# A change to a kernel

A Trainium2 kernel in raw Bass. Each change is traced through the code before it is run; then its result is given, and at the end why.

## The inputs

From the reference program:

~~~python
kernel_name = 'mk_adaln_d1_jaxref_r4_0bc225'
~~~

The reference program's inputs, by name, type and shape:

~~~text
L0_attn_x: float32 [8, 2048, 256]
L0_attn_w_qkv: float32 [256, 1536]
L0_attn_b_qkv: float32 [1536]
L0_attn_w_fc: float32 [512, 256]
L0_attn_b_fc: float32 [256]
L0_attn_gamma: float32 [256]
L0_attn_beta: float32 [256]
L0_ffn_W_r: float32 [256, 256]
L0_ffn_W_k: float32 [256, 256]
L0_ffn_W_v: float32 [256, 256]
L0_ffn_mu_r: float32 [256]
L0_ffn_mu_k: float32 [256]
L0_c: float32 [8, 256]
L0_wmod: float32 [256, 1536]
~~~

## The kernel

This version passes the check below. Parts that the changes do not touch are left out, as marked.

~~~python
from contextlib import ExitStack
import concourse.bass as bass
from concourse import mybir
F32 = mybir.dt.float32
ALU = mybir.AluOpType
ACT = mybir.ActivationFunctionType
AX = mybir.AxisListType.X
P = 128
def adaln_block(nc, x, w_qkv, b_qkv, w_fc, b_fc, gamma, beta, w_r, w_k, w_v, mu_r, mu_k, c, wmod, out):
    B, L, D = x.shape
    HD = w_fc.shape[0]
    DX = 64
    H = HD // DX
    KD = D // P
    NP = H // 2
    CT = 512
    CH = L // CT
    NT = CT // P
    LAST = D - 1
    QK = 2 * HD
    SM_SCALE = float(DX) ** -0.5
    EPS_LN, EPS_ATT = 1e-5, 1e-6
    assert (KD, NP, NT, CH) == (2, 4, 4, 4)
    x_v = x.rearrange("b (j t p) d -> b j p t d", p=P, t=NT)
    out_v = out.rearrange("b (j t p) d -> b j p t d", p=P, t=NT)
    with ExitStack() as ctx:
        def sb(name, shape):
            return ctx.enter_context(nc.sbuf_tensor(name, shape, F32))
        def bank(name):
            return ctx.enter_context(nc.psum_tensor(name, [P, 512], F32))
        def sem(name):
            return ctx.enter_context(nc.semaphore(name))
        gram = bank("gram")
        tr = [bank(f"tr{h}") for h in range(KD)]
        att = [bank(f"att{q}") for q in range(2)]
        work = [bank(f"work{w}") for w in range(3)]
# ... lines 37 to 43 stand in the diff
        wfc_c = sb("wfc_c", [P, NP, D])
        w_ffn_t = sb("w_ffn_t", [P, 3, KD, D])
        mu_col = sb("mu_col", [P, 2, KD])
        wv_t = sb("wv_t", [P, NP, D])
# ... lines 48 to 51 left out
        vb_col = sb("vb_col", [P, NP, B])
        col8 = sb("col8", [B, 2])
        fc_mean = sb("fc_mean", [P, NP])
# ... lines 55 to 58 left out
        wvf = sb("wvf", [P, KD, D])
# ... lines 60 to 62 left out
        wqk_aug = sb("wqk_aug", [P, KD, QK])
        wv_mod = sb("wv_mod", [P, NP, D])
        wv_aug = sb("wv_aug", [P, NP, D])
        res_d = sb("res_d", [P, KD, D])
        res = sb("res", [P, KD, D])
        g_sb = sb("g_sb", [P, KD, D])
        gq = sb("gq", [P, KD, HD])
        s_max = sb("s_max", [P, NP])
        s_dif = sb("s_dif", [P, NP, DX])
        s_exp = sb("s_exp", [P, NP, DX])
        s_sum = sb("s_sum", [P, NP])
        s_inv = sb("s_inv", [P, NP])
        attn = sb("attn", [P, NP, P])
        pv_t = sb("pv_t", [P, NP, D])
        m_sb = sb("m_sb", [P, KD, D])
        x_in = sb("x_in", [P, CH, NT, D])
        xb = sb("xb", [P, CH, NT, D])
        z = sb("z", [P, 2, NT, D])
        z_t = sb("z_t", [P, CH, KD, CT])
        st_a = sb("st_a", [P, CH, NT, 6])
        ag_a = sb("ag_a", [P, CH, 8, NT])
# ... lines 84 to 88 left out
        x2 = sb("x2", [P, CH, NT, D])
        st_2 = sb("st_2", [P, 2, NT, 6])
        ag_2 = sb("ag_2", [P, 2, 8, NT])
        z2 = sb("z2", [P, NT, D])
# ... lines 93 to 95 left out
        k_act = sb("k_act", [P, KD, CT])
        th_r = sb("th_r", [P, NT, D])
        y = sb("y", [P, 2, NT, D])
        dif = t_buf[:].rearrange("p t d -> p (t d)").rearrange("p (k n) -> p k n", k=KD)
        wmod_sb = x2[:, 0:3].rearrange("p j t d -> p (j t d)").rearrange("p (k n) -> p k n", k=KD)
# ... lines 101 to 106 left out
        bqk8 = z2[0:B].rearrange("p t d -> p (t d)")
        c_sb, gamma8, beta8, bfc8 = (t_buf[0:B, n] for n in range(4))
        ident_ready = sem("ident_ready")
        const_ready = sem("const_ready")
# ... lines 111 to 133 left out
        now_ready = sem("now_ready")
        prep_step = sem("prep_step")
        qk_ready = sem("qk_ready")
# ... lines 137 to 142 stand in the diff
        score_done = sem("score_done")
        sm_step = sem("sm_step")
        s_dif_ready = sem("s_dif_ready")
# ... lines 146 to 148 left out
        pv_ready = sem("pv_ready")
        m_done = sem("m_done")
        m_ready = sem("m_ready")
# ... lines 152 to 161 left out
        ve_o_done = sem("ve_o_done")
        rs_o_ready = sem("rs_o_ready")
        t_done = sem("t_done")
# ... lines 165 to 170 stand in the diff
        h2_ready = sem("h2_ready")
        dif_done = sem("dif_done")
        xk_ready = sem("xk_ready")
        xr_ready = sem("xr_ready")
        k_done = sem("k_done")
        k_pos_ready = sem("k_pos_ready")
        k_act_ready = sem("k_act_ready")
        r_done = sem("r_done")
        th_ready = sem("th_ready")
        o_done = sem("o_done")
        ro_ready = sem("ro_ready")
        y_ready = sem("y_ready")
        y_stored = [sem(f"y_stored{s}") for s in range(2)]
        def wait_past(eng, semaphore, count):
            if not isinstance(count, int) or count > 0:
                eng.wait_ge(semaphore, count)
        block = ctx.enter_context(nc.Block())
        @block.sync
        def _(sp):
            def load_x(b, j):
                sp.dma_start(x_in[:, j], x_v[b, j]).then_inc(x_loaded[j], 16)
            def load_rows(b):
                src = scratch[b, 0:4 * D].partition_broadcast(P)
                sp.dma_start(rows[:].rearrange("p r d -> p (r d)"), src).then_inc(rows_loaded, 16)
                sp.dma_start(wqk_aug[P - 1:P, KD - 1, :], scratch[b, 4 * D:4 * D + QK].unsqueeze(0)).then_inc(edge_loaded, 16)
# ... lines 196 to 200 left out
            def next_rows(b):
                sp.wait_ge(xb_ready, CH * b)
                sp.wait_ge(now_ready, b)
                sp.wait_ge(m_ready, b)
# ... lines 205 to 239 left out
        @block.gpsimd
        def _(pool):
            def build_constants():
                nc.gpsimd.memset(ident[:], 0.0).then_inc(pool_step, 1)
# ... lines 244 to 246 left out
                nc.gpsimd.affine_select(out=ident[:], in_=ident[:], compare_op=ALU.not_equal, fill=1.0, base=0,
                                        pattern=[[-1, P]], channel_multiplier=1).then_inc(ident_ready, 1)
                nc.gpsimd.affine_select(out=ident_c[:], in_=ident_c[:], compare_op=ALU.not_equal, fill=1.0 - 1.0 / D,
# ... lines 250 to 262 stand in the diff
                nc.gpsimd.tensor_tensor(ag[:, 1], st[:, :, 1], st[:, :, 4], ALU.subtract)
                nc.gpsimd.tensor_tensor(ag[:, 2], st[:, :, 2], st[:, :, 5], ALU.add).then_inc(ag_step, 1)
                pool.wait_ge(ag_step, 4 * i + 1)
                nc.gpsimd.tensor_tensor(ag[:, 3], ag[:, 0], half[:], ALU.mult)
                nc.gpsimd.tensor_tensor(ag[:, 4], ag[:, 1], ag[:, 1], ALU.mult)
                nc.gpsimd.tensor_scalar(ag[:, 5], ag[:, 2], 1.0 / D, eps, ALU.mult, ALU.add).then_inc(ag_step, 1)
                pool.wait_ge(ag_step, 4 * i + 2)
                nc.gpsimd.tensor_tensor(ag[:, 4], ag[:, 4], quarter[:], ALU.mult).then_inc(ag_step, 1)
                pool.wait_ge(ag_step, 4 * i + 3)
                nc.gpsimd.tensor_tensor(ag[:, 6], ag[:, 4], ag[:, 5], ALU.add).then_inc(ag_step, 1)
                pool.wait_ge(ag_step, 4 * i + 4)
                nc.gpsimd.tensor_tensor(ag[:, 7], ag[:, 6], neg_half[:], ALU.pow).then_inc(ready, 1)
# ... lines 275 to 281 stand in the diff
                nc.gpsimd.tensor_tensor(ve_o[:, s], ssq[:, s], eps_att[:], ALU.add).then_inc(ve_o_done, 1)
                pool.wait_ge(ve_o_done, i + 1)
                nc.gpsimd.tensor_tensor(rs_o[:, s], ve_o[:, s], neg_half[:], ALU.pow).then_inc(rs_o_ready, 1)
            def make_xb(b, j, first=False):
                pool.wait_ge(x_loaded[j], 16 * (b + 1))
                pool.wait_ge(rows_loaded, 16 * (b + 1))
                if not first:
                    pool.wait_ge(x2_ready, CH * (b - 1) + j + 1)
                nc.gpsimd.tensor_tensor(xb[:, j], x_in[:, j], rows[:, 2].unsqueeze(1).to_broadcast([P, NT, D]),
                                        ALU.add).then_inc(xb_ready, 1)
            def prep_wv(b):
                pool.wait_ge(rows_loaded, 16 * (b + 1))
                wait_past(pool, m_ready, b)
                nc.gpsimd.tensor_tensor(wv_mod[:], wv_t[:], rows[:, 0].unsqueeze(1).to_broadcast([P, NP, D]),
                                        ALU.mult).then_inc(wv_step, 1)
                pool.wait_ge(wv_step, b + 1)
# ... lines 298 to 345 stand in the diff
            pool.wait_ge(w_copied, 5)
            pool.wait_ge(vb_ready, 1)
            prep_wv(0)
            for j in range(CH):
                make_xb(0, j, first=True)
# ... lines 351 to 354 left out
        @block.scalar
        def _(act):
            def load_weights():
# ... lines 358 to 363 left out
                with nc.allow_non_contiguous_dma(reason="three short vectors onto partitions"):
                    act.dma_start(bv_col[:], b_qkv[QK:3 * HD].rearrange("(n p) -> p n", p=P)).then_inc(small_loaded, 16)
                    act.dma_start(mu_col[:, 0], mu_r.rearrange("(k p) -> p k", p=P)).then_inc(small_loaded, 16)
                    act.dma_start(mu_col[:, 1], mu_k.rearrange("(k p) -> p k", p=P)).then_inc(small_loaded, 16)
                act.dma_start(wfc_c[:], w_fc.rearrange("(n p) d -> p n d", p=P)).then_inc(wfc_loaded, 16)
            def setup():
                act.wait_ge(c_turned, 1)
                nc.scalar.activation(th_c[:], work[0][:, 0:KD * B], ACT.Tanh, scale=0.5).then_inc(c_tanh, 1)
                for n, (dst, src) in enumerate([
                        (wv_t[:, 0:2], gram), (wv_t[:, 2:4], att[0]),
                        (w_ffn_t[:, 0], work[0]), (w_ffn_t[:, 1], work[1]), (w_ffn_t[:, 2], work[2])]):
                    act.wait_ge(w_turned, n + 1)
                    nc.scalar.activation(dst.rearrange("p a d -> p (a d)"), src[:], ACT.Copy).then_inc(w_copied, 1)
            def copy_z_t(b, j):
                i = CH * b + j
                for h in range(KD):
                    act.wait_ge(z_turned, 2 * i + h + 1)
# ... lines 381 to 398 stand in the diff
                for t in range(NT):
                    if t % 2 == 0:
                        act.wait_ge(att_done, 2 * i + t // 2 + 1)
                    sq = nc.scalar.activation(sq_junk[:, t], att[t // 2][:, (t % 2) * D:(t % 2 + 1) * D], ACT.Square,
                                              scale=float(D) ** -0.5, accum_out=ssq[:, s, t:t + 1])
                sq.then_inc(ssq_ready, 1)
            def copy_h2(b, j):
                i = CH * b + j
                for h in range(KD):
# ... lines 408 to 424 stand in the diff
                    squares(b, j)
                    if j:
                        copy_h2(b, j - 1)
                    if not last:
# ... lines 429 to 444 stand in the diff
            setup()
# ... lines 446 to 451 stand in the diff
            row_steps(0, False)
            with act.Fori(1, B - 1) as b:
                row_steps(b, False)
            row_steps(B - 1, True)
        @block.vector
        def _(dve):
            def setup():
                dve.wait_ge(c_tanh, 1)
                nc.vector.scalar_tensor_tensor(silu_u[:], th_c[:], 1.0, work[0][:, 0:KD * B], ALU.add,
                                               ALU.mult).then_inc(row8_step, 1)
                dve.wait_ge(row8_step, 1)
                nc.vector.tensor_scalar(silu[:], silu_u[:], 0.5, None, ALU.mult).then_inc(silu_ready, 1)
# ... lines 464 to 466 left out
                for m, add in enumerate((0.0, 1.0, 0.0, 1.0)):
                    ins = nc.vector.tensor_scalar(flat[:, m * w:(m + 1) * w], att[0][:, m * w:(m + 1) * w], add, None, ALU.add)
                ins.then_inc(mod_col_ready, 1)
                dve.wait_ge(small_loaded, 16 * 8)
                nc.vector.tensor_scalar(row8[:, 0:D], work[0][0:B, D:2 * D], 1.0, None, ALU.add)
                steps = 1
                for n, src in enumerate((work[1][0:B, 0:D], work[2][0:B, D:2 * D])):
                    size, sign = tmp8[:, 2 * n], tmp8[:, 2 * n + 1]
                    nc.vector.tensor_scalar(sign, src, -1.0, None, ALU.mult).then_inc(row8_step, 1)
# ... lines 476 to 478 left out
                    nc.vector.tensor_scalar(sign, src, 0.0, 2.0, ALU.is_ge, ALU.mult).then_inc(row8_step, 1)
                    nc.vector.tensor_scalar(size, size, 0.25, None, ALU.max).then_inc(row8_step, 1)
                    dve.wait_ge(row8_step, steps + 4)
                    nc.vector.scalar_tensor_tensor(size, sign, -1.0, size, ALU.add, ALU.mult).then_inc(row8_step, 1)
                    dve.wait_ge(row8_step, steps + 5)
                    steps += 5
                nc.vector.tensor_tensor(row8[:, D:2 * D], tmp8[:, 0], gamma8, ALU.mult)
                nc.vector.tensor_tensor(row8[:, 2 * D:3 * D], tmp8[:, 0], beta8, ALU.mult)
                nc.vector.tensor_scalar(row8[:, 3 * D:4 * D], tmp8[:, 2], 0.5, None, ALU.mult)
                e = 4 * D + QK
                nc.vector.scalar_tensor_tensor(row8[:, e:e + D], work[0][0:B, 0:D], 0.0, bfc8, ALU.add, ALU.add,
                                               accum_out=col8[:, 0:1]).then_inc(row8_step, 1)
                dve.wait_ge(row8_step, steps + 1)
                nc.vector.tensor_scalar(col8[:, 1:2], col8[:, 0:1], 1.0 / D, None, ALU.mult).then_inc(row8_step, 1)
                dve.wait_ge(row8_step, steps + 2)
                nc.vector.tensor_scalar(row8[:, e:e + D], row8[:, e:e + D], col8[:, 1:2], None,
                                        ALU.subtract).then_inc(row8_step, 1)
# ... lines 496 to 500 left out
                for p in range(NP):
                    ins = nc.vector.tensor_scalar(vb_col[:, p], att[1][:, p * B:(p + 1) * B], bv_col[:, p:p + 1], None, ALU.add)
                ins.then_inc(vb_ready, 1)
                dve.wait_ge(wfc_loaded, 16)
                nc.vector.tensor_reduce(fc_mean[:], wfc_c[:], AX, ALU.add).then_inc(fc_step, 1)
                dve.wait_ge(fc_step, 1)
                nc.vector.tensor_scalar(fc_mean[:], fc_mean[:], 1.0 / D, None, ALU.mult).then_inc(fc_step, 1)
                dve.wait_ge(fc_step, 2)
                for p in range(NP):
                    ins = nc.vector.tensor_scalar(wfc_c[:, p], wfc_c[:, p], fc_mean[:, p:p + 1], None, ALU.subtract)
                ins.then_inc(fc_ready, 1)
            def stats_a(b, j):
                i = CH * b + j
                dve.wait_ge(x_loaded[j], 16 * (b + 1))
                for t in range(NT):
                    ins = nc.vector.bn_stats(st_a[:, j, t], x_in[:, j, t])
                ins.then_inc(st_a_done, 1)
            def make_z(b, j, first=False):
                i = CH * b + j
                dve.wait_ge(rs_a_ready, i + 1)
                if not (first and j < 2):
                    dve.wait_ge(z_turned, 2 * (i - 2) + 2)
                for t in range(NT):
                    ins = nc.vector.tensor_scalar(z[:, j % 2, t, 0:LAST], x_in[:, j, t, 0:LAST], ag_a[:, j, 3, t:t + 1],
                                                  ag_a[:, j, 7, t:t + 1], ALU.subtract, ALU.mult)
                ins.then_inc(z_ready, 1)
            def make_x2(b, j):
                i, s = CH * b + j, j % 2
                wait_past(dve, xr_ready, i)
                dve.wait_ge(rs_o_ready, i + 1)
                for t in range(NT):
                    ins = nc.vector.scalar_tensor_tensor(t_buf[:, t], att[t // 2][:, (t % 2) * D:(t % 2 + 1) * D],
                                                         rs_o[:, s, t:t + 1], g_row[:], ALU.mult, ALU.mult)
                ins.then_inc(t_done, 1)
                dve.wait_ge(t_done, i + 1)
                dve.wait_ge(xb_ready, i + 1)
                nc.vector.tensor_tensor(x2[:, j], t_buf[:], xb[:, j], ALU.add).then_inc(x2_ready, 1)
            def stats_2(b, j):
                i, s = CH * b + j, j % 2
                dve.wait_ge(x2_ready, i + 1)
# ... lines 541 to 553 stand in the diff
                prev = h2t[:, :, j * CT:(j + 1) * CT]
                nc.vector.tensor_tensor(dif, h2t[:, :, 1 + j * CT:1 + (j + 1) * CT], prev, ALU.subtract).then_inc(dif_done, 1)
                dve.wait_ge(dif_done, i + 1)
                for n, (dst, ready) in enumerate(((xk, xk_ready), (xr, xr_ready))):
                    for h in range(KD):
# ... lines 559 to 565 stand in the diff
                for q in range(2):
# ... lines 567 to 573 stand in the diff
                nc.vector.tensor_tensor(wvf[:], w_ffn_t[:, 2], rows[:, 3].unsqueeze(1).to_broadcast([P, KD, D]),
                                        ALU.mult).then_inc(now_ready, 1)
                dve.wait_ge(now_ready, b + 1)
            def prep_qk(b):
                dve.wait_ge(rows_loaded, 16 * (b + 1))
                nc.vector.tensor_scalar(neg_d[:], rows[:, 0, LAST:D], -1.0, None, ALU.mult).then_inc(prep_step, 1)
                nc.vector.tensor_copy(d_now[:], mod_col[:, 2:4, b]).then_inc(prep_step, 1)
                dve.wait_ge(prep_step, 4 * b + 2)
                nc.vector.tensor_scalar(wqk_l[:], wqk_last[:], neg_d[:], None, ALU.mult).then_inc(prep_step, 1)
                for k in range(KD):
                    ins = nc.vector.tensor_scalar(res_d[:, k], ident_c[:, k], d_now[:, k:k + 1], None, ALU.mult)
                ins.then_inc(prep_step, 1)
                dve.wait_ge(prep_step, 4 * b + 4)
                for k in range(KD):
                    n = P if k < KD - 1 else P - 1
                    nc.vector.scalar_tensor_tensor(wqk_aug[0:n, k], wqkv_sb[0:n, k, 0:QK], d_now[0:n, k:k + 1],
                                                   wqk_l[0:n], ALU.mult, ALU.add)
                    ins = nc.vector.scalar_tensor_tensor(res[0:n, k], last_c[0:n], neg_d[0:n], res_d[0:n, k],
                                                         ALU.mult, ALU.add)
                ins.then_inc(qk_ready, 1)
            def softmax_dif(b):
# ... lines 595 to 606 stand in the diff
            def softmax_norm(b):
                dve.wait_ge(exp_done, b + 1)
                nc.vector.tensor_reduce(s_sum[:], s_exp[:], AX, ALU.add).then_inc(sm_step, 1)
# ... lines 610 to 612 left out
                for g in range(2):
                    lo = g * DX
                    ins = nc.vector.tensor_tensor(attn[lo:lo + DX, :, lo:lo + DX], s_exp[lo:lo + DX],
                                                  s_inv[lo:lo + DX].unsqueeze(2).to_broadcast([DX, NP, DX]), ALU.mult)
                ins.then_inc(attn_ready, 1)
# ... lines 618 to 672 stand in the diff
            stats_a(0, 1)
            make_z(0, 0, first=True)
            stats_a(0, 2)
            make_z(0, 1, first=True)
            stats_a(0, 3)
            prep_qk(0)
            make_z(0, 2, first=True)
            make_z(0, 3, first=True)
# ... lines 681 to 687 left out
        @block.tensor
        def _(pe):
            mm = nc.tensor.matmul
            def setup():
                pe.wait_ge(ident_ready, 1)
                pe.wait_ge(c_loaded, 16)
                for k in range(KD):
                    ins = nc.tensor.transpose(work[0][:, k * B:(k + 1) * B], c_sb[:, k * P:(k + 1) * P], ident[0:B, 0:B])
# ... lines 696 to 698 left out
                for n in range(3):
                    for k in range(KD):
                        mm(work[n][0:B, :], silu[:, k * B:(k + 1) * B], wmod_sb[:, k, n * 512:(n + 1) * 512],
                           start=(k == 0), stop=(k == KD - 1))
                for n, m in enumerate((0, 1, 2, 3, 6, 7, 8, 9)):
                    for k in range(KD):
                        ins = mm(att[0][:, n * B:(n + 1) * B], wmod_sb[:, k, m * P:(m + 1) * P], silu[:, k * B:(k + 1) * B],
# ... lines 706 to 709 left out
                for g in range(2):
                    for k in range(KD):
                        mm(tr[g][0:B, :], mod_col[:, k, :], wqkv_sb[:, k, g * HD:(g + 1) * HD],
                           start=(k == 0), stop=(k == KD - 1))
                for p in range(NP):
                    for k in range(KD):
                        ins = mm(att[1][:, p * B:(p + 1) * B], wqkv_sb[:, k, QK + p * P:QK + (p + 1) * P], mod_col[:, k, :],
                                 start=(k == 0), stop=(k == KD - 1))
                ins.then_inc(bias_done, 1)
                for g, dst in enumerate((gram, att[0])):
                    for n in range(2):
                        p = 2 * g + n
                        for k in range(KD):
                            ins = nc.tensor.transpose(dst[:, n * D + k * P:n * D + (k + 1) * P],
                                                      wqkv_sb[:, k, QK + p * P:QK + (p + 1) * P], ident[:])
# ... lines 725 to 727 left out
                for n in range(3):
                    for ch in range(KD):
                        for dh in range(KD):
                            ins = nc.tensor.transpose(work[n][:, ch * D + dh * P:ch * D + (dh + 1) * P],
                                                      w_ffn[:, n, dh, ch * P:(ch + 1) * P], ident[:])
                    ins.then_inc(w_turned, 1)
            def gram_and_turn(b, j, first=False):
# ... lines 735 to 744 stand in the diff
                    ins.then_inc(gram_done, 1)
                if first:
                    if j:
# ... lines 748 to 750 left out
                for h in range(KD):
                    for t in range(NT):
                        ins = nc.tensor.transpose(tr[h][:, t * P:(t + 1) * P], z[:, j % 2, t, h * P:(h + 1) * P], ident[:])
                    ins.then_inc(z_turned, 1)
            def attention(b, j):
                i = CH * b + j
                pe.wait_ge(m_ready, b + 1)
                pe.wait_ge(z_t_ready, 2 * i + 2)
                wait_past(pe, t_done, i)
                for q in range(2):
                    for t in (2 * q, 2 * q + 1):
                        for k in range(KD):
                            ins = mm(att[q][:, (t % 2) * D:(t % 2 + 1) * D], z_t[:, j, k, t * P:(t + 1) * P], m_sb[:, k],
                                     start=(k == 0), stop=(k == KD - 1))
                    ins.then_inc(att_done, 1)
            def turn_z2(b, j, last):
                i = CH * b + j
                pe.wait_ge(z2_ready, i + 1)
                if not last:
                    pe.wait_ge(z_t_ready, 2 * (i + CH) + 2)
                else:
                    wait_past(pe, h2_ready, 2 * i)
                for h in range(KD):
# ... lines 774 to 790 stand in the diff
                pe.wait_ge(xr_ready, i + 1)
                for q in range(2):
                    if q == 0:
                        wait_past(pe, ro_ready, 2 * i)
                    else:
                        pe.wait_ge(k_pos_ready, 2 * i + 1)
                    for t in (2 * q, 2 * q + 1):
                        for ch in range(KD):
# ... lines 799 to 854 stand in the diff
                for j in range(CH):
                    attention(b, j)
                    if j:
# ... lines 858 to 886 stand in the diff
            with pe.Fori(1, B - 1) as b:
                row_steps(b, False)
# ... lines 889 to 907 left out
~~~

## The check

Each version is built for the chip and then run in the instruction-level simulator with its race detector on. The run must end, and the outputs must be finite and agree with the reference within bounds. A version can fail by a data race, a semaphore race, a deadlock, NaN or inf, wrong values, a read of memory that it has not written, or a refusal by the build. The simulator fills memory that was never written with NaN and refuses most reads of bytes that still belong to an earlier tile.

## Change 1, to the kernel above

~~~diff
--- before.py
+++ after.py
@@ -37,7 +37,8 @@
         ident = sb("ident", [P, P])
         ident_c = sb("ident_c", [P, KD, D])
         last_c = sb("last_c", [P, D])
-        neg_half, half, quarter, eps_att = (sb(n, [P, NT]) for n in ("neg_half", "half", "quarter", "eps_att"))
+        neg_half, half, quarter, minus_one, eps_att = (
+            sb(n, [P, NT]) for n in ("neg_half", "half", "quarter", "minus_one", "eps_att"))
         wqkv_sb = sb("wqkv_sb", [P, KD, 3 * HD])
         wqk_last = sb("wqk_last", [P, QK])
         bv_col = sb("bv_col", [P, NP])
@@ -137,6 +138,8 @@
         wv_step = sem("wv_step")
         wv_ready = sem("wv_ready")
         gram_done = sem("gram_done")
+        g_up_ready = sem("g_up_ready")
+        gram_turned = sem("gram_turned")
         g_ready = sem("g_ready")
         gq_done = sem("gq_done")
         gq_ready = sem("gq_ready")
@@ -165,6 +168,7 @@
         x2_ready = sem("x2_ready")
         st_2_done = sem("st_2_done")
         ag_2_step = sem("ag_2_step")
+        rs_2_step = sem("rs_2_step")
         rs_2_ready = sem("rs_2_ready")
         z2_ready = sem("z2_ready")
         z2_turned = sem("z2_turned")
@@ -250,13 +254,14 @@
                                         base=0, pattern=[[P, KD], [-1, D]], channel_multiplier=1).then_inc(const_ready, 1)
                 nc.gpsimd.memset(last_c[:, LAST:D], 1.0 - 1.0 / D).then_inc(const_ready, 1)
                 nc.gpsimd.memset(half[:], 0.5).then_inc(const_ready, 1)
+                nc.gpsimd.memset(minus_one[:], -1.0).then_inc(const_ready, 1)
                 nc.gpsimd.memset(quarter[:], 0.25).then_inc(const_ready, 1)
                 nc.gpsimd.memset(eps_att[:], EPS_ATT).then_inc(const_ready, 1)
                 nc.gpsimd.memset(neg_half[:], -0.5).then_inc(const_ready, 1)
                 nc.gpsimd.memset(attn[:], 0.0).then_inc(const_ready, 1)
                 nc.gpsimd.memset(h2t[:, :, 0:1], 0.0).then_inc(const_ready, 1)
                 nc.gpsimd.memset(z[:, :, :, LAST:D], 1.0).then_inc(const_ready, 1)
-                pool.wait_ge(const_ready, 9)
+                pool.wait_ge(const_ready, 10)
             def layernorm_factors(i, st, ag, st_done, ag_step, ready, eps):
                 pool.wait_ge(st_done, i + 1)
                 nc.gpsimd.tensor_tensor(ag[:, 0], st[:, :, 1], st[:, :, 4], ALU.add)
@@ -275,7 +280,11 @@
             def rstd_a(b, j):
                 layernorm_factors(CH * b + j, st_a[:, j], ag_a[:, j], st_a_done, ag_a_step, rs_a_ready, EPS_LN)
             def rstd_2(b, j):
-                layernorm_factors(CH * b + j, st_2[:, j % 2], ag_2[:, j % 2], st_2_done, ag_2_step, rs_2_ready, EPS_LN)
+                i, ag = CH * b + j, ag_2[:, j % 2]
+                layernorm_factors(i, st_2[:, j % 2], ag, st_2_done, ag_2_step, rs_2_step, EPS_LN)
+                nc.gpsimd.tensor_tensor(ag[:, 0], ag[:, 3], minus_one[:], ALU.mult).then_inc(rs_2_step, 1)
+                pool.wait_ge(rs_2_step, 2 * i + 2)
+                nc.gpsimd.tensor_tensor(ag[:, 1], ag[:, 0], ag[:, 7], ALU.mult).then_inc(rs_2_ready, 1)
             def rstd_o(b, j):
                 i, s = CH * b + j, j % 2
                 pool.wait_ge(ssq_ready, i + 1)
@@ -298,48 +307,28 @@
                 nc.gpsimd.tensor_tensor(wv_aug[:, :, 0:LAST], wv_mod[:, :, 0:LAST],
                                         wv_mod[:, :, LAST:D].to_broadcast([P, NP, LAST]), ALU.subtract)
                 nc.gpsimd.tensor_copy(wv_aug[:, :, LAST], vb_col[:, :, b]).then_inc(wv_ready, 1)
-            def square_k(b, j):
-                i = CH * b + j
-                pool.wait_ge(k_pos_ready, 2 * i + 2)
-                nc.gpsimd.tensor_tensor(k_act[:], k_act[:], k_act[:], ALU.mult).then_inc(k_act_ready, 1)
             def add_y(b, j):
                 i, s = CH * b + j, j % 2
                 pool.wait_ge(ro_ready, 2 * i + 2)
                 nc.gpsimd.tensor_tensor(y[:, s], y[:, s], x2[:, j], ALU.add).then_inc(y_ready, 1)
             def row_steps(b, last):
                 n = b + 1
-                if not last:
-                    rstd_a(n, 0)
-                    rstd_a(n, 1)
-                rstd_o(b, 0)
-                if not last:
-                    make_xb(n, 0)
-                rstd_2(b, 0)
-                if not last:
-                    rstd_a(n, 2)
-                    prep_wv(n)
-                rstd_o(b, 1)
-                if not last:
-                    make_xb(n, 1)
-                rstd_2(b, 1)
-                if not last:
-                    rstd_a(n, 3)
-                square_k(b, 0)
-                rstd_o(b, 2)
-                if not last:
-                    make_xb(n, 2)
-                rstd_2(b, 2)
-                add_y(b, 0)
-                square_k(b, 1)
-                rstd_o(b, 3)
-                if not last:
-                    make_xb(n, 3)
-                rstd_2(b, 3)
-                add_y(b, 1)
-                square_k(b, 2)
-                add_y(b, 2)
-                square_k(b, 3)
-                add_y(b, 3)
+                for j in range(CH):
+                    if not last and j == 0:
+                        rstd_a(n, 0)
+                        rstd_a(n, 1)
+                    if j > 1:
+                        add_y(b, j - 2)
+                    rstd_o(b, j)
+                    rstd_2(b, j)
+                    if not last:
+                        if j + 2 < CH:
+                            rstd_a(n, j + 2)
+                        make_xb(n, j)
+                        if j == 1:
+                            prep_wv(n)
+                add_y(b, CH - 2)
+                add_y(b, CH - 1)
             build_constants()
             for j in range(CH):
                 rstd_a(0, j)
@@ -381,18 +370,22 @@
                     nc.scalar.activation(z_t[:, j, h], tr[h][:], ACT.Copy).then_inc(z_t_ready, 1)
             def copy_gram(b):
                 act.wait_ge(gram_done, b + 1)
-                nc.scalar.activation(g_sb[:].rearrange("p k d -> p (k d)"), gram[:], ACT.Copy).then_inc(g_ready, 1)
+                nc.scalar.activation(g_sb[:, 0], gram[:, 0:D], ACT.Copy)
+                nc.scalar.activation(g_sb[:, 1, P:D], gram[:, D:D + P], ACT.Copy).then_inc(g_up_ready, 1)
+            def copy_gram_low(b):
+                act.wait_ge(gram_turned, b + 1)
+                nc.scalar.activation(g_sb[:, 1, 0:P], gram[:, D + P:2 * D], ACT.Copy).then_inc(g_ready, 1)
             def copy_gq(b):
                 for m in range(KD):
                     act.wait_ge(gq_done, 2 * b + m + 1)
-                    nc.scalar.activation(gq[:, m], work[1 + m][:], ACT.Copy).then_inc(gq_ready, 1)
+                    nc.scalar.activation(gq[:, m], att[m][:], ACT.Copy).then_inc(gq_ready, 1)
             def exps(b):
                 act.wait_ge(s_dif_ready, b + 1)
                 nc.scalar.activation(s_exp[:], s_dif[:], ACT.Exp, scale=SM_SCALE).then_inc(exp_done, 1)
             def copy_pv(b):
                 for g in range(2):
                     act.wait_ge(pv_done, 2 * b + g + 1)
-                    nc.scalar.activation(pv_t[:, 2 * g:2 * g + 2].rearrange("p n d -> p (n d)"), work[1 + g][:],
+                    nc.scalar.activation(pv_t[:, 2 * g:2 * g + 2].rearrange("p n d -> p (n d)"), att[g][:],
                                          ACT.Copy).then_inc(pv_ready, 1)
             def squares(b, j):
                 i, s = CH * b + j, j % 2
@@ -408,17 +401,24 @@
                     act.wait_ge(z2_turned, 2 * i + h + 1)
                     nc.scalar.activation(h2t[:, h, 1 + j * CT:1 + (j + 1) * CT], tr[h][:], ACT.Identity,
                                          bias=mod_now[:, h:h + 1], scale=mod_now[:, 2 + h:3 + h]).then_inc(h2_ready, 1)
-            def relu_k(b, j):
+            def k_and_r(b, j):
                 i = CH * b + j
                 for h in range(KD):
                     act.wait_ge(k_done, 2 * i + h + 1)
                     nc.scalar.activation(k_act[:, h], work[h][:], ACT.Relu).then_inc(k_pos_ready, 1)
-            def tanh_r(b, j):
-                i = CH * b + j
+                act.wait_ge(k_pos_ready, 2 * i + 2)
+                nc.scalar.activation(k_act[:], k_act[:], ACT.Square).then_inc(k_act_ready, 1)
                 for q in range(2):
                     act.wait_ge(r_done, 2 * i + q + 1)
                     nc.scalar.activation(th_r[:, 2 * q:2 * q + 2].rearrange("p t d -> p (t d)"), work[2 - 2 * q][:],
                                          ACT.Tanh, scale=0.5).then_inc(th_ready, 1)
+            def make_z2(b, j):
+                i, s = CH * b + j, j % 2
+                act.wait_ge(rs_2_ready, i + 1)
+                for t in range(NT):
+                    ins = nc.scalar.activation(z2[:, t], x2[:, j, t], ACT.Identity, bias=ag_2[:, s, 1, t:t + 1],
+                                               scale=ag_2[:, s, 7, t:t + 1])
+                ins.then_inc(z2_ready, 1)
             def row_steps(b, last):
                 n = b + 1
                 for j in range(CH):
@@ -429,16 +429,15 @@
                         copy_z_t(n, j)
                         if j == CH - 1:
                             copy_gram(n)
+                            copy_gram_low(n)
                     if j:
-                        relu_k(b, j - 1)
-                        tanh_r(b, j - 1)
+                        k_and_r(b, j - 1)
+                    make_z2(b, j)
+                copy_h2(b, CH - 1)
                 if not last:
                     copy_gq(n)
-                copy_h2(b, CH - 1)
-                if not last:
                     exps(n)
-                relu_k(b, CH - 1)
-                tanh_r(b, CH - 1)
+                k_and_r(b, CH - 1)
                 if not last:
                     copy_pv(n)
             load_weights()
@@ -446,6 +445,7 @@
             for j in range(CH):
                 copy_z_t(0, j)
             copy_gram(0)
+            copy_gram_low(0)
             copy_gq(0)
             exps(0)
             copy_pv(0)
@@ -541,13 +541,6 @@
                 for t in range(NT):
                     ins = nc.vector.bn_stats(st_2[:, s, t], x2[:, j, t])
                 ins.then_inc(st_2_done, 1)
-            def make_z2(b, j):
-                i, s = CH * b + j, j % 2
-                dve.wait_ge(rs_2_ready, i + 1)
-                for t in range(NT):
-                    ins = nc.vector.tensor_scalar(z2[:, t], x2[:, j, t], ag_2[:, s, 3, t:t + 1], ag_2[:, s, 7, t:t + 1],
-                                                  ALU.subtract, ALU.mult)
-                ins.then_inc(z2_ready, 1)
             def mix(b, j):
                 i = CH * b + j
                 dve.wait_ge(h2_ready, 2 * i + 2)
@@ -559,7 +552,7 @@
                         ins = nc.vector.scalar_tensor_tensor(dst[:, h], dif[:, h], mu_col[:, 1 - n, h:h + 1], prev[:, h],
                                                              ALU.mult, ALU.add)
                     ins.then_inc(ready, 1)
-            def gate_o(b, j, banks):
+            def gate_o(b, j):
                 i, s = CH * b + j, j % 2
                 wait_past(dve, y_stored[s], 16 * (2 * b + j // 2))
                 dve.wait_ge(th_ready, 2 * i + 2)
@@ -567,7 +560,7 @@
                     dve.wait_ge(o_done, 2 * i + q + 1)
                     nc.vector.scalar_tensor_tensor(y[:, s, 2 * q:2 * q + 2].rearrange("p t d -> p (t d)"),
                                                    th_r[:, 2 * q:2 * q + 2].rearrange("p t d -> p (t d)"), 1.0,
-                                                   work[banks[q]][:], ALU.add, ALU.mult).then_inc(ro_ready, 1)
+                                                   work[1 + q][:], ALU.add, ALU.mult).then_inc(ro_ready, 1)
             def take_rows(b):
                 nc.vector.tensor_copy(g_row[:], rows[:, 1])
                 nc.vector.tensor_copy(mod_now[:], mod_col[:, 4:8, b])
@@ -595,12 +588,12 @@
                 dve.wait_ge(score_done, b + 1)
                 for g in range(2):
                     lo = g * DX
-                    block = work[0][lo:lo + DX, :].rearrange("p (n e) -> p n e", n=NP)[:, :, lo:lo + DX]
+                    block = gram[lo:lo + DX, :].rearrange("p (n e) -> p n e", n=NP)[:, :, lo:lo + DX]
                     nc.vector.tensor_reduce(s_max[lo:lo + DX], block, AX, ALU.max).then_inc(sm_step, 1)
                 dve.wait_ge(sm_step, 4 * b + 2)
                 for g in range(2):
                     lo = g * DX
-                    block = work[0][lo:lo + DX, :].rearrange("p (n e) -> p n e", n=NP)[:, :, lo:lo + DX]
+                    block = gram[lo:lo + DX, :].rearrange("p (n e) -> p n e", n=NP)[:, :, lo:lo + DX]
                     ins = nc.vector.tensor_tensor(s_dif[lo:lo + DX], block,
                                                   s_max[lo:lo + DX].unsqueeze(2).to_broadcast([DX, NP, DX]), ALU.subtract)
                 ins.then_inc(s_dif_ready, 1)
@@ -618,55 +611,43 @@
             def make_m(b):
                 dve.wait_ge(m_done, b + 1)
                 dve.wait_ge(edge_loaded, 32 * (b + 1))
-                nc.vector.tensor_tensor(m_sb[:].rearrange("p k d -> p (k d)"), work[2][:],
+                nc.vector.tensor_tensor(m_sb[:].rearrange("p k d -> p (k d)"), gram[:],
                                         res[:].rearrange("p k d -> p (k d)"), ALU.add).then_inc(m_ready, 1)
             def row_steps(b, last):
                 n = b + 1
-                take_rows(b)
-                if not last:
-                    stats_a(n, 0)
-                    stats_a(n, 1)
-                    make_z(n, 0)
-                make_x2(b, 0)
-                if not last:
-                    make_z(n, 1)
-                stats_2(b, 0)
-                if not last:
-                    stats_a(n, 2)
-                make_z2(b, 0)
-                if not last:
-                    prep_qk(n)
-                mix(b, 0)
-                make_x2(b, 1)
-                if not last:
-                    make_z(n, 2)
-                stats_2(b, 1)
-                if not last:
-                    stats_a(n, 3)
-                make_z2(b, 1)
-                mix(b, 1)
-                make_x2(b, 2)
-                if not last:
-                    make_z(n, 3)
-                stats_2(b, 2)
-                make_z2(b, 2)
-                gate_o(b, 0, (1, 2))
-                mix(b, 2)
-                make_x2(b, 3)
-                stats_2(b, 3)
-                make_z2(b, 3)
-                gate_o(b, 1, (1, 2))
-                mix(b, 3)
+                for j in range(CH):
+                    if j > 1:
+                        gate_o(b, j - 2)
+                    if not last:
+                        if j == 0:
+                            stats_a(n, 0)
+                            stats_a(n, 1)
+                        elif j + 1 < CH:
+                            stats_a(n, j + 1)
+                    if j == 0:
+                        take_rows(b)
+                    if not last:
+                        if j == 0:
+                            make_z(n, 0)
+                        if j + 1 < CH and j:
+                            make_z(n, j + 1)
+                    if j:
+                        mix(b, j - 1)
+                    make_x2(b, j)
+                    stats_2(b, j)
+                    if not last and j == 0:
+                        make_z(n, 1)
+                        prep_qk(n)
+                gate_o(b, CH - 2)
+                mix(b, CH - 1)
                 if not last:
                     softmax_dif(n)
-                gate_o(b, 2, (1, 2))
-                if not last:
                     softmax_norm(n)
-                gate_o(b, 3, (0, 1))
+                gate_o(b, CH - 1)
                 if not last:
                     make_m(n)
             setup()
-            dve.wait_ge(const_ready, 9)
+            dve.wait_ge(const_ready, 10)
             dve.wait_ge(wqkv_loaded, 16)
             dve.wait_ge(w_copied, 5)
             stats_a(0, 0)
@@ -735,10 +716,10 @@
                 i = CH * b + j
                 pe.wait_ge(z_ready, i + 1)
                 if j == 0 and not first:
-                    pe.wait_ge(g_ready, b)
+                    pe.wait_ge(m_ready, b)
                 for t in range(NT):
                     for k in range(KD):
-                        ins = mm(gram[:, k * D:(k + 1) * D], z[:, j % 2, t, k * P:(k + 1) * P], z[:, j % 2, t, :],
+                        ins = mm(gram[:, k * D:(k + 1) * D - k * P], z[:, j % 2, t, k * P:(k + 1) * P], z[:, j % 2, t, k * P:D],
                                  start=(j == 0 and t == 0 and k == 0), stop=(j == CH - 1 and t == NT - 1),
                                  skip_group_check=True)
                 if j == CH - 1:
@@ -774,17 +755,13 @@
                     for t in range(NT):
                         ins = nc.tensor.transpose(tr[h][:, t * P:(t + 1) * P], z2[:, t, h * P:(h + 1) * P], ident[:])
                     ins.then_inc(z2_turned, 1)
-            def ffn_in(b, j, last):
+            def ffn_in(b, j):
                 i = CH * b + j
                 pe.wait_ge(xk_ready, i + 1)
                 wait_past(pe, th_ready, 2 * i)
-                if j == 0:
-                    wait_past(pe, ro_ready, 2 * i)
-                if j == CH - 1 and not last:
-                    pe.wait_ge(s_dif_ready, b + 2)
                 for dh in range(KD):
-                    if dh == 1 and j:
-                        pe.wait_ge(ro_ready, 2 * i - 1)
+                    if dh == 1:
+                        wait_past(pe, ro_ready, 2 * i - 1)
                     for ch in range(KD):
                         ins = mm(work[dh][:], w_ffn_t[:, 1, ch, dh * P:(dh + 1) * P], xk[:, ch], start=(ch == 0), stop=(ch == KD - 1))
                     ins.then_inc(k_done, 1)
@@ -799,56 +776,49 @@
                             ins = mm(work[2 - 2 * q][:, (t % 2) * D:(t % 2 + 1) * D], xr[:, ch, t * P:(t + 1) * P],
                                      w_ffn_t[:, 0, ch], start=(ch == 0), stop=(ch == KD - 1))
                     ins.then_inc(r_done, 1)
-            def ffn_out(b, j, banks, last):
+            def ffn_out(b, j):
                 i = CH * b + j
                 pe.wait_ge(now_ready, b + 1)
                 pe.wait_ge(k_act_ready, i + 1)
-                pe.wait_ge(th_ready, 2 * i + 2)
-                if j == CH - 1 and not last:
-                    pe.wait_ge(pv_ready, 2 * (b + 1) + 1)
                 for q in range(2):
+                    if q == 1:
+                        pe.wait_ge(th_ready, 2 * i + 1)
                     for t in (2 * q, 2 * q + 1):
                         for ch in range(KD):
-                            ins = mm(work[banks[q]][:, (t % 2) * D:(t % 2 + 1) * D], k_act[:, ch, t * P:(t + 1) * P], wvf[:, ch],
+                            ins = mm(work[1 + q][:, (t % 2) * D:(t % 2 + 1) * D], k_act[:, ch, t * P:(t + 1) * P], wvf[:, ch],
                                      start=(ch == 0), stop=(ch == KD - 1))
                     ins.then_inc(o_done, 1)
-            def gram_q(b, first=False):
+            def turn_gram(b):
+                pe.wait_ge(g_up_ready, b + 1)
+                nc.tensor.transpose(gram[:, D + P:2 * D], g_sb[:, 0, P:D], ident[:]).then_inc(gram_turned, 1)
+            def gram_q(b):
                 pe.wait_ge(g_ready, b + 1)
                 pe.wait_ge(qk_ready, b + 1)
                 pe.wait_ge(edge_loaded, 32 * (b + 1))
-                if not first:
-                    i = CH * (b - 1) + 2
-                    pe.wait_ge(k_pos_ready, 2 * i + 2)
-                    pe.wait_ge(th_ready, 2 * i + 1)
+                wait_past(pe, t_done, CH * b)
                 for m in range(KD):
                     for k in range(KD):
-                        ins = mm(work[1 + m][:], g_sb[:, k, m * P:(m + 1) * P], wqk_aug[:, k, 0:HD], start=(k == 0), stop=(k == KD - 1))
+                        ins = mm(att[m][:], g_sb[:, k, m * P:(m + 1) * P], wqk_aug[:, k, 0:HD], start=(k == 0), stop=(k == KD - 1))
                     ins.then_inc(gq_done, 1)
-            def scores(b, first=False):
+            def scores(b):
                 pe.wait_ge(gq_ready, 2 * b + 2)
-                if not first:
-                    pe.wait_ge(th_ready, 2 * (CH * (b - 1) + 2) + 2)
                 for p in range(NP):
                     for m in range(KD):
-                        ins = mm(work[0][:, p * P:(p + 1) * P], gq[:, m, p * P:(p + 1) * P], wqk_aug[:, m, HD + p * P:HD + (p + 1) * P],
+                        ins = mm(gram[:, p * P:(p + 1) * P], gq[:, m, p * P:(p + 1) * P], wqk_aug[:, m, HD + p * P:HD + (p + 1) * P],
                                  start=(m == 0), stop=(m == KD - 1))
                 ins.then_inc(score_done, 1)
-            def wv_attn(b, first=False):
+            def wv_attn(b):
                 pe.wait_ge(attn_ready, b + 1)
                 pe.wait_ge(wv_ready, b + 1)
-                if not first:
-                    i = CH * (b - 1) + 3
-                    pe.wait_ge(k_pos_ready, 2 * i + 2)
-                    pe.wait_ge(th_ready, 2 * i + 1)
                 for p in range(NP):
-                    ins = mm(work[1 + p // 2][:, (p % 2) * D:(p % 2 + 1) * D], attn[:, p], wv_aug[:, p], start=True, stop=True)
+                    ins = mm(att[p // 2][:, (p % 2) * D:(p % 2 + 1) * D], attn[:, p], wv_aug[:, p], start=True, stop=True)
                     if p % 2:
                         ins.then_inc(pv_done, 1)
             def make_m(b):
                 pe.wait_ge(pv_ready, 2 * b + 2)
                 for k in range(KD):
                     for p in range(NP):
-                        ins = mm(work[2][:, k * D:(k + 1) * D], pv_t[:, p, k * P:(k + 1) * P], wfc_c[:, p], start=(p == 0), stop=(p == NP - 1))
+                        ins = mm(gram[:, k * D:(k + 1) * D], pv_t[:, p, k * P:(k + 1) * P], wfc_c[:, p], start=(p == 0), stop=(p == NP - 1))
                 ins.then_inc(m_done, 1)
             def row_steps(b, last):
                 n = b + 1
@@ -858,29 +828,30 @@
                         turn_z2(b, j - 1, last)
                     if not last:
                         gram_and_turn(n, j)
-                    if j > 1:
-                        ffn_out(b, j - 2, (1, 2), last)
                     if j:
-                        ffn_in(b, j - 1, last)
+                        ffn_in(b, j - 1)
+                    if not last and j == CH - 1:
+                        turn_gram(n)
+                    if j:
+                        ffn_out(b, j - 1)
+                turn_z2(b, CH - 1, last)
                 if not last:
                     gram_q(n)
-                turn_z2(b, CH - 1, last)
-                if not last:
                     scores(n)
-                ffn_out(b, CH - 2, (1, 2), last)
-                ffn_in(b, CH - 1, last)
+                ffn_in(b, CH - 1)
                 if not last:
                     wv_attn(n)
-                ffn_out(b, CH - 1, (0, 1), last)
+                ffn_out(b, CH - 1)
                 if not last:
                     make_m(n)
             setup()
             pe.wait_ge(w_copied, 5)
             for j in range(CH):
                 gram_and_turn(0, j, first=True)
-            gram_q(0, first=True)
-            scores(0, first=True)
-            wv_attn(0, first=True)
+            turn_gram(0)
+            gram_q(0)
+            scores(0)
+            wv_attn(0)
             pe.wait_ge(fc_ready, 1)
             make_m(0)
             row_steps(0, False)
~~~

### Trace

1. Hunks in order.
 - Constants: new SBUF tensor `minus_one` [P, NT]; new semaphores `g_up_ready`, `gram_turned`, `rs_2_step`; `const_ready` total 9 to 10.
 - Pool: `rstd_2` adds two multiplies into `ag_2` rows 0 and 1; `square_k` goes; `row_steps` is reordered.
 - ACT: `copy_gram` reads only gram columns 0:384; new `copy_gram_low` reads 384:512; `copy_gq` and `copy_pv` read `att`; `relu_k`/`tanh_r` become `k_and_r` with the square inside; `make_z2` moves here; `row_steps` is reordered.
 - DVE: `make_z2` leaves; `gate_o` reads `work[1 + q]`; softmax and `make_m` read `gram`; `row_steps` becomes a loop, with `take_rows` after two `stats_a`.
 - PE: `gram` holds the upper blocks only; new `turn_gram`; `gram_q` and `wv_attn` write `att`; `scores` and `make_m` write `gram`; `ffn_in`/`ffn_out` waits and `row_steps` change.

2. Constants. The added memset makes ten `const_ready` increments against `pool.wait_ge(const_ready, 10)`, and the DVE waits for 10 too. `minus_one` is written before its first read in `rstd_2`. `minus_one` itself holds 16 bytes per partition.

3. Pool `rstd_2`. For i=0, `layernorm_factors` raises `rs_2_step` to 1 with `ag[:, 7]`, the next multiply raises it to 2, and `pool.wait_ge(rs_2_step, 2 * i + 2)` asks for 2. For i=5 the wait is 12 against 12. Row 3 was finished under the earlier `ag_step` waits. The result, bias = -mean * rstd and scale = rstd, gives the same normalisation as before.

4. Does `ag_2` or `z2` get overwritten while ACT reads or PE transposes? Slot s is rewritten at i+2 after `stats_2(i+2)`. The DVE passes `mix(i+1)` before that, which waits for `h2_ready`, and that needs `copy_h2(i+1)`, later on ACT than `make_z2(i)`. For `z2`, ACT runs `copy_h2(b, j - 1)`, which waits for both `z2_turned` counts of chunk j-1, before `make_z2(b, j)`. Both are ordered.

5. Gram arithmetic. k=0 writes columns 0:256. k=1 writes 256:384 with `z[..., P:D]`, width 128 on both sides. The one `start` clears the bank's bits, so k=1's first matmul overwrites, as the Trainium skill's PSUM page gives for a clear bit. `turn_gram` fills 384:512 with the transpose of `g_sb[:, 0, P:D]`, which is the missing lower block. The layout is right.

6. Bank reuse.
 - `gram_q` writes `att` after `wait_past(pe, t_done, CH * b)`, and `t_done` follows the squares through `rs_o_ready`.
 - `wv_attn` rewrites `att` after `scores` has passed `gq_ready` 2b+2.
 - `attention` of the next row waits for `m_ready`, downstream of `pv_ready`.
 - For `gram`, `gram_q` waits for `g_ready`, then come `scores`, the softmax reads, `attn_ready`, and `make_m`; the next Gram waits with `pe.wait_ge(m_ready, b)`.
 No two engines meet in a bank here.

7. `work` banks in the feed-forward part, chunk i.
 - work[0] for k waits for `th_ready` 2i.
 - work[1] waits for `ro_ready` 2i-1 (skipped at i=0, where the count is -1).
 - r into work[2] waits for `ro_ready` 2i; r into work[0] waits for `k_pos_ready` 2i+1.
 - o into work[1] waits for `k_act_ready` i+1; o into work[2] waits for `th_ready` 2i+1.
 Every earlier reader is covered.

8. `take_rows(b)` now follows `stats_a(n, 0)`. Could the SP queue hold the x load behind `next_rows`, whose `sp.wait_ge(now_ready, b)` needs `take_rows`? The SP order is in lines left out, so this stays open and carries no weight.

9. Queue order, row b=0 (n=1), not last. At j=1, PE runs attention(0,1), `turn_z2(0,0)`, `gram_and_turn(1,1)`, `ffn_in(0,0)`, `ffn_out(0,0)`. ACT runs squares, `copy_h2(0,0)`, `copy_z_t(1,1)`, `k_and_r(0,0)`, `make_z2(0,1)`. `ffn_in` needs relu h=0 for its second r half, and ACT reaches it with nothing owed by PE beyond `gram_and_turn`. The trip goes through.

10. Trip j=2 has the same shape with chunk 1. `gate_o(0,0)` comes first on the DVE and needs `ffn_out(0,0)`, issued at j=1. Through `k_and_r(0,1)`, `k_pos_ready` reaches 4.

11. Trip j=3 adds the Gram steps. PE order:
 - attention(0,3), `turn_z2(0,2)`, `gram_and_turn(1,3)`, raising `gram_done`;
 - `ffn_in(0,2)`;
 - `turn_gram(1)`, then `ffn_out(0,2)`.
 ACT order:
 - squares, `copy_h2(0,2)`, `copy_z_t(1,3)`;
 - `copy_gram(1)`, then `copy_gram_low(1)`;
 - `k_and_r(0,2)`, then `make_z2(0,3)`.

12. Can `ffn_in(0,2)` finish before ACT reaches `k_and_r(0,2)`? The second half, from `pe.wait_ge(xr_ready, i + 1)`, has no `def` between it and `ffn_in`'s k loop, so it belongs to `ffn_in`. At q=1 it runs `pe.wait_ge(k_pos_ready, 2 * i + 1)` with i=2, a wait for 5. The only increments are the Relu activations in `k_and_r`, two per chunk: chunks 0 and 1 give 4. The fifth is the first relu of `k_and_r(0,2)`.

13. ACT stands before that relu, in `copy_gram_low(1)`: `act.wait_ge(gram_turned, b + 1)` with b=1, a wait for 2. The prologue's `turn_gram(0)` gave 1. The second increment is the transpose in `turn_gram(1)`, behind `ffn_in(0,2)` on PE. So PE waits for ACT's relu and ACT waits for PE's transpose. Each engine takes its waits in program order, and no other increment feeds either semaphore, so nothing breaks the cycle.

14. Does the prologue escape? There PE issues `turn_gram(0)` straight after the four chunks and ACT runs `copy_gram(0)`, `copy_gram_low(0)` with no feed-forward step between. It completes, and the stall falls in the first row's last trip. `row_steps(0, False)` always takes that path.

15. Weighing. The printed additions show no earlier race, bad operand or unwritten read. The SP order question would also end as a hang. The PE/ACT cycle at row 0, j=3 is certain on every schedule: `k_pos_ready` stays at 4 with PE asking 5, and `gram_turned` stays at 1 with ACT asking 2. The forecast is a deadlock.

Verdict before the run: it deadlocks (chance of passing: 2 in 100).

### Result

The version deadlocked.

~~~text
DeadlockException: Deadlock detected!
simulate(): machine quiescent with 37 timeline(s) still parked — deadlock:
  core 0 I-102: parked on SemWait { wait: SyncWait { sync_type: semaphore, id: 179, ant_name: Some("y_ready"), wait_mode: sem_ge_imm, wait_value: Some(3), wait_reg: None }, receive_overhead_ns: 0 }
  core 0 I-1036: parked on SemWait { wait: SyncWait { sync_type: semaphore, id: 132, ant_name: Some("gram_turned"), wait_mode: sem_ge_imm, wait_value: Some(2), wait_reg: None }, receive_overhead_ns: 8 }
  core 0 I-1666: parked on SemWait { wait: SyncWait { sync_type: semaphore, id: 176, ant_name: Some("th_ready"), wait_mode: sem_ge_imm, wait_value: Some(6), wait_reg: None }, receive_overhead_ns: 11 }
[cut]
~~~

## Trying a fix

Steps 11 to 13 found this cycle. The message's `gram_turned` wait for 2 is `copy_gram_low(1)`; `th_ready` 6 is `gate_o(0,2)` starved behind it. PE's `k_pos_ready` wait for 5 falls in the cut. `copy_gram_low` must follow `k_and_r`; moving it leaves `turn_gram` after `ffn_in` as intended.

~~~diff
--- before.py
+++ after.py
@@ -430,7 +430,8 @@
                         if j == CH - 1:
                             copy_gram(n)
-                            copy_gram_low(n)
                     if j:
                         k_and_r(b, j - 1)
+                    if not last and j == CH - 1:
+                        copy_gram_low(n)
                     make_z2(b, j)
                 copy_h2(b, CH - 1)
~~~

`k_and_r(0,2)` now supplies `k_pos_ready` 5, so `ffn_in(0,2)` ends, `turn_gram(1)` raises `gram_turned` to 2 and ACT copies the lower block before `gram_q(1)` needs `g_ready`. All counts stay, and no buffer is added. The row's tail, never reached so far, traces through without a cycle, and its banks have ordered readers. Left-out SP order and waits in later rows remain the main risk, a modest one. Chance of passing: 87 in 100.

The patched version passed the check.

The run confirms the cure: every row now completes, the tail included, with no change to a count or buffer; a chip was not tried. The left-out SP order that the forecast feared holds in the simulator. The patch gives up copying the lower block before `k_and_r(b, 2)`. Issuing `turn_gram(n)` before `ffn_in` on PE should break the same cycle, but no run tested that. So "must follow `k_and_r`" was too strong: with PE's order kept, the copy has to follow only the first Relu of that `k_and_r`, which gives the fifth `k_pos_ready`.

## Why change 1 failed

The rule comes from the code: each engine meets its waits in program order, and a wait ends only if its increment can still be issued. Before the change `copy_gram` waited only for `gram_done`, which PE raises before `ffn_in`, so ACT owed PE no return trip. A chip would hang too (not run): the Trainium skill's page on debugging hangs names an unsatisfiable set of semaphore waits as a usual cause.

The trace in hindsight. The forecast before the first run was right. Steps 11 to 13 decided it, by setting the two engine orders side by side and counting what each semaphore could still receive. Step 8 rested on left-out SP lines and said so. The patched version moves only an ACT call and passes, so the order of `take_rows` and the x loads causes no hang in the simulator. The same pass bears out there the bank orders of steps 6 and 7, the `ag_2` and `z2` reuse of step 4 and the transposed Gram block of step 5.

To carry over. When a change adds a round trip between two engines (a copy, a transpose, a copy back), list both engines' program orders for that trip. For each signal of the trip, check that no block placed before the step that raises it waits, directly or through a third engine, on a block placed after the step that waits for it. Here `ffn_in` stood before `turn_gram` and waited on `k_and_r`, which stood after `copy_gram_low`.
